# A change to a kernel

A Trainium2 kernel in raw Bass. Each change is traced through the code before it is run; then its result is given, and at the end why.

## The inputs

From the reference program:

~~~python
kernel_name = 'mk_lm_tower_d1_tok_ids1024_r4_4e2a29'
~~~

The reference program's inputs, by name, type and shape:

~~~text
x: int32 [4, 512]
L0_tok_weight: float32 [256, 50257]
L0_tok_bias: float32 [256]
L0_attn_x_r: float32 [1, 1, 256]
L0_attn_x_w: float32 [1, 1, 256]
L0_attn_x_k: float32 [1, 1, 256]
L0_attn_x_v: float32 [1, 1, 256]
L0_attn_x_a: float32 [1, 1, 256]
L0_attn_x_g: float32 [1, 1, 256]
L0_attn_w0: float32 [1, 1, 256]
L0_attn_w1: float32 [256, 64]
L0_attn_w2: float32 [64, 256]
L0_attn_a0: float32 [1, 1, 256]
L0_attn_a1: float32 [256, 64]
L0_attn_a2: float32 [64, 256]
L0_attn_v0: float32 [1, 1, 256]
L0_attn_v1: float32 [256, 32]
L0_attn_v2: float32 [32, 256]
L0_attn_g1: float32 [256, 128]
L0_attn_g2: float32 [128, 256]
L0_attn_k_k: float32 [1, 1, 256]
L0_attn_k_a: float32 [1, 1, 256]
L0_attn_r_k: float32 [4, 64]
L0_attn_Wr: float32 [256, 256]
L0_attn_Wk: float32 [256, 256]
L0_attn_Wv: float32 [256, 256]
L0_attn_Wo: float32 [256, 256]
L0_attn_ln_w: float32 [256]
L0_attn_ln_b: float32 [256]
L0_ffn_w_red: float32 [256, 16]
L0_ffn_wg: float32 [8, 16]
L0_ffn_W1: float32 [8, 256, 512]
L0_ffn_b1: float32 [8, 512]
L0_ffn_W2: float32 [8, 512, 256]
L0_ffn_b2: float32 [8, 256]
~~~

## The kernel

This version passes the check below. Parts that the changes do not touch are left out, as marked.

~~~python
from contextlib import ExitStack
import concourse.bass as bass
from concourse import mybir
F32 = mybir.dt.float32
U32 = mybir.dt.uint32
ALU = mybir.AluOpType
ACT = mybir.ActivationFunctionType
AX = mybir.AxisListType
B, T, C = 4, 512, 256
H, HS = 4, 64
L = 32
TILES = T // L
CH = 4
SLABS = TILES // CH
BLK = CH * B
NT = BLK * L
UN = 2 * CH * 2
E, HID, G = 8, 512, 16
HC = HID // 128
DECAY = -0.6065306597126334
LN_EPS, GN_EPS = 1e-5, 0.00064
VECS = ["x_r", "x_w", "x_k", "x_v", "x_a", "x_g", "w0", "a0", "v0", "k_k", "k_a", "r_k", "ln_w", "ln_b"]
CONSTS = [("ident", 128), ("ones_bd", 128), ("mean_bd", 128), ("strict_bd", 128), ("upto", L), ("pairs", L),
          ("eye", L), ("low", 4 * L), ("half", 2), ("iota", E)]
def build(nc, table, tokens, tok_bias, cvec, consts, W, w1, w2, a1, a2, v1, v2, g1, g2, w_red, wg, W1, b1, W2, b2, out):
    ctx = ExitStack()
    with ctx:
        def sem(name):
            return ctx.enter_context(nc.semaphore(name))
        at = [0]
        WORDS = 52000
        arena = ctx.enter_context(nc.sbuf_tensor("arena", [128, WORDS], F32))
        def carve(*dims):
            n = 1
            for d in dims:
                n *= d
            flat = arena[:, at[0]:at[0] + n]
            at[0] += n
            assert at[0] <= WORDS, at[0]
            if len(dims) == 1:
                return flat
            names = "abcdef"[:len(dims)]
            return flat.rearrange(f"p ({' '.join(names)}) -> p {' '.join(names)}",
                                  **{k: d for k, d in zip(names[:-1], dims[:-1])})
        res = carve(TILES, C)
        cst = {}
# ... lines 47 to 54 left out
        eps_ln = carve(1)
        eps_gn = carve(1)
        ids = carve(TILES).bitcast(U32)
        ident = cst["ident"]
        shared = at[0]
        bias_rows = carve(C)
        w_sb = {k: carve(2, C) for k in "rkvo"}
        w1_sb, a1_sb, v1_sb, g1_sb = carve(2, 64), carve(2, 64), carve(2, 32), carve(2, 128)
        w2_sb, a2_sb, v2_sb, g2_sb = carve(C), carve(C), carve(C), carve(C)
        xT = carve(2, CH + 1, B * L)
        def over(start, *dims):
            keep = at[0]
            at[0] = start
            buf = carve(*dims)
            at[0] = keep
            return buf
# ... lines 71 to 109 left out
        xn2 = carve(TILES, C)
        xT2 = carve(2, TILES * 128)
        red = carve(TILES * 128)
        logits, ex, onehot, picked = carve(TILES, E), carve(TILES, E), carve(TILES, E), carve(TILES, E)
        top, topf = carve(TILES, E), carve(TILES, E)
        topi = carve(TILES, E).bitcast(U32)
        esum, score = carve(TILES), carve(TILES)
        pickedT = carve(TILES * 128)
        wred_sb = carve(2, G)
        wg_sb, wgn, wgsq, wgT = carve(G), carve(G), carve(G), carve(E)
        wgs = carve(2)
        b1_sb = carve(E, HC)
        b2_sb = carve(C)
        W1_sb = [carve(2, HID) for _ in range(2)]
        W2_sb = [carve(HC, C) for _ in range(2)]
        hT = [carve(HC, NT) for _ in range(2)]
        ps = ctx.enter_context(nc.psum_tensor("ps", [128, 8, 512], F32))
        names = """consts_in weights_in ids_in rows_in ffn_in wexp_in0 wexp_in1 biased stats1_ok mom1_ok sd1_ok zeroed rstd1_ok
        xn_ok xT_ps xT_carry xT_ok xx_ok mix_ok  k_ps r_ps v_ps lv_ps lw_ps vg_ps la_ps w_ps lg_ps a_ps g_ps
        k_ok r_ok v_ok lv_ok lw_ok vg_ok la_ok w_ok lg_ok a_ok g_ok
        kk_ok sq_ok nrm_ps nrm_ok nmax_ok ninv_ok kkn_ok scan_ok prod_ok invp_ok t1_ok k2_ok rkr_ok rt_ps rtv_ok
        vd_ok vs_ok v2_ok vbd_ok ar_ok abd_ok bn_ok bbd_ok kbd_ok m_ps tok_ps tok_ok vcmp_ok
        masks_ok u0_ok x_ps x_ok t_ps t_ok u_ok ubd_ok
        w_ps_c w_ok_c sa_ps sa_ok sabd_ok s_ps y_ps s_sum s_ok sbd_ok yT_ok mean_ps yd_ok ysq_ok var_ps ysd_ok
        yinv_ok yz1 yz2 yz3 z_ok o_ps slab_ok
        stats2_ok mom2_ok sd2_ok rstd2_ok xn2_ok xT2_ps xT2_ok red_ps red_ok wgsq_ok wgsum_ok wgsd_ok wgmax_ok wginv_ok wgn_ok
        wgT_ps wgT_ok lg2_ps lg2_ok topv_ok topi_ok topf_ok onehot_ok dif_ok exp_ok esum_ok score_ok picked_ok
        pT_ps pT_ok b2_ps b2_ok h_ps h_ok o2_ps o2_ok  out_done""".split()
        s = {n: sem(n) for n in names}
        block = ctx.enter_context(nc.Block())
        def unit(p, c, b):
            return (p * CH + c) * 2 + b // 2
        @block.sync
        def _(sp):
            at_c = 0
            for name, width in CONSTS:
                sp.dma_start(cst[name], consts[:, at_c:at_c + width]).then_inc(s["consts_in"], 16)
                at_c += width
            sp.dma_start(cv, cvec[:, :]).then_inc(s["consts_in"], 16)
            sp.dma_start(bias_rows, tok_bias[:, :]).then_inc(s["consts_in"], 16)
            for n, key in enumerate("rkvo"):
                sp.dma_start(w_sb[key], W[n]).then_inc(s["weights_in"], 16)
            for dst, src in ((w1_sb, w1), (a1_sb, a1), (v1_sb, v1), (g1_sb, g1)):
                sp.dma_start(dst, src[:, :, :]).then_inc(s["weights_in"], 16)
            for dst, src, rows in ((w2_sb, w2, 64), (a2_sb, a2, 64), (v2_sb, v2, 32), (g2_sb, g2, 128)):
                sp.dma_start(dst[0:rows, :], src[:, :]).then_inc(s["weights_in"], 16)
            sp.wait_ge(s["slab_ok"], SLABS + 1)
            sp.dma_start(wred_sb, w_red[:, :, :]).then_inc(s["ffn_in"], 16)
            sp.dma_start(wg_sb[0:E, :], wg[:, :]).then_inc(s["ffn_in"], 16)
            sp.dma_start(b1_sb, b1[:, :, :]).then_inc(s["ffn_in"], 16)
            sp.dma_start(b2_sb[0:E, :], b2[:, :]).then_inc(s["ffn_in"], 16)
            for e in range(E):
                if e >= 2:
                    sp.wait_ge(s["o2_ps"], (e - 1) * TILES)
                sp.dma_start(W1_sb[e % 2], W1[e]).then_inc(s[f"wexp_in{e % 2}"], 16)
                sp.dma_start(W2_sb[e % 2], W2[e]).then_inc(s[f"wexp_in{e % 2}"], 16)
            for t in range(TILES):
                sp.wait_ge(s["o2_ok"], (E - 1) * TILES + t + 1)
                sp.dma_start(out[t], res[:, t, :]).then_inc(s["out_done"], 16)
            sp.wait_ge(s["out_done"], 16 * TILES)
        @block.gpsimd
        def _(pool):
            pool.dma_start(ids, tokens[:, :]).then_inc(s["ids_in"], 16)
            pool.wait_ge(s["ids_in"], 16)
            for t in range(TILES):
                pool.indirect_dma_start(out=res[:, t, :], out_offset=None, in_=table[:, :],
                                        in_offset=bass.IndirectOffsetOnAxis(ap=ids[:, t:t + 1], axis=0)
                                        ).then_inc(s["rows_in"], 16)
            with pool.Fori(0, SLABS) as i:
                n = i + 1
                pool.wait_ge(s["v_ok"], n)
                pool.wait_ge(s["slab_ok"], n)
                nc.gpsimd.tensor_tensor(v2nd, v, v, ALU.subtract).then_inc(s["vd_ok"], 1)
                pool.wait_ge(s["vd_ok"], n)
                pool.wait_ge(s["vg_ok"], n)
                nc.gpsimd.tensor_tensor(v2nd, v2nd, vgate, ALU.mult).then_inc(s["vs_ok"], 1)
                pool.wait_ge(s["vs_ok"], n)
                nc.gpsimd.tensor_tensor(v2nd, v2nd, v, ALU.add).then_inc(s["v2_ok"], 1)
        @block.scalar
        def _(act):
            act.wait_ge(s["mom1_ok"], 1)
            nc.scalar.activation(stdev, moments[:, :, 1], ACT.Sqrt, bias=eps_ln).then_inc(s["sd1_ok"], 1)
            act.wait_ge(s["zeroed"], 1)
            act.wait_ge(s["consts_in"], 16 * (len(CONSTS) + 2))
            with act.Fori(0, SLABS) as i:
                n = i + 1
                act.wait_ge(s["xT_ps"], n)
                nc.scalar.copy(xT[:, :, 0, :], xT[:, :, CH, :]).then_inc(s["xT_carry"], 1)
                act.wait_ge(s["xT_carry"], n)
                nc.scalar.copy(xT[:, :, 1:CH + 1, :], ps[:, 0:2, :].rearrange("p a (c t) -> p a c t", c=CH)).then_inc(s["xT_ok"], 1)
# ... lines 200 to 209 left out
                def sigmoid2(dst, bank, bias, ready, done):
                    act.wait_ge(s[ready], n)
                    nc.scalar.activation(dst[:, 0, :], ps[:, bank, :], ACT.Sigmoid, bias=vec[bias][:, 0:1])
                    nc.scalar.activation(dst[:, 1, :], ps[:, bank + 1, :], ACT.Sigmoid, bias=vec[bias][:, 1:2]).then_inc(s[done], 1)
# ... lines 214 to 272 left out
            act.wait_ge(s["wgsum_ok"], 1)
            nc.scalar.activation(wgs[0:E, 1:2], wgs[0:E, 0:1], ACT.Sqrt).then_inc(s["wgsd_ok"], 1)
            for t in range(0, TILES, CH):
                act.wait_ge(s["xT2_ps"], t // CH + 1)
                nc.scalar.copy(xT2[:, :, t * 128:(t + CH) * 128], ps[:, 0:2, :]).then_inc(s["xT2_ok"], 1)
            for t in range(SLABS):
                act.wait_ge(s["red_ps"], t + 1)
                nc.scalar.copy(red[0:G, t * NT:(t + 1) * NT], ps[0:G, 2 + t % 2, :]).then_inc(s["red_ok"], 1)
            act.wait_ge(s["dif_ok"], 1)
            nc.scalar.activation(ex, ex, ACT.Exp).then_inc(s["exp_ok"], 1)
            for e in range(E):
                for sl in range(SLABS):
                    g = e * SLABS + sl
                    if g >= 2:
                        act.wait_ge(s["o2_ps"], CH * (g - 1))
                    for m in range(HC):
                        act.wait_ge(s["h_ps"], g * HC + m + 1)
                        nc.scalar.activation(hT[g % 2][:, m, :], ps[:, m % 4, :], ACT.Gelu,
                                             bias=b1_sb[:, e, m:m + 1]).then_inc(s["h_ok"], 1)
        @block.vector
        def _(dve):
            V = nc.vector
            V.memset(eps_ln, LN_EPS)
            V.memset(eps_gn, GN_EPS).then_inc(s["slab_ok"], 1)
            V.memset(scan_keep, 1.0)
            V.memset(state, 0.0)
# ... lines 299 to 301 left out
            for buf in (a_bd, b_bd, k_bd, v_bd, u_bd):
                last = V.memset(buf, 0.0)
            last.then_inc(s["zeroed"], 1)
            dve.wait_ge(s["zeroed"], 1)
            V.memset(scan_keep.rearrange("p (b t) -> p b t", t=L)[:, :, 0:1], 0.0).then_inc(s["zeroed"], 1)
# ... lines 307 to 310 left out
                V.tensor_tensor(res[:, t, :], res[:, t, :], bias_rows, ALU.add).then_inc(s["biased"], 1)
# ... lines 312 to 321 left out
            with dve.Fori(0, SLABS) as i:
# ... lines 323 to 395 left out
                def per_unit(mask):
                    return mask.unsqueeze(1).broadcast_to([128, UN, L])
# ... lines 398 to 405 left out
                V.tensor_tensor(u_c, u_c, per_unit(cst["eye"]), ALU.add).then_inc(s["u_ok"], 1)
# ... lines 407 to 444 left out
                dve.wait_ge(s["yz2"], n)
                V.tensor_tensor(yd, yd, rtv, ALU.add).then_inc(s["yz3"], 1)
                dve.wait_ge(s["yz3"], n)
                V.tensor_tensor(tmp, yd, gate, ALU.mult).then_inc(s["z_ok"], 1)
                dve.wait_ge(s["o_ps"], n)
                rows = res[:, bass.ds(i * CH, CH), :].rearrange("p t c -> p (t c)")
                V.tensor_tensor(rows, ps[:, 4:6, :].rearrange("p a x -> p (a x)"), rows, ALU.add).then_inc(s["slab_ok"], 1)
            dve.wait_ge(s["slab_ok"], SLABS + 1)
            for t in range(TILES):
                V.bn_stats(stats[:, t, :], res[:, t, :]).then_inc(s["stats2_ok"], 1)
            for t in range(TILES):
                dve.wait_ge(s["stats2_ok"], t + 1)
                last = V.bn_aggr(moments[:, t, :], stats[:, t, :])
            last.then_inc(s["mom2_ok"], 1)
            dve.wait_ge(s["ffn_in"], 64)
            V.tensor_tensor(wgsq[0:E, :], wg_sb[0:E, :], wg_sb[0:E, :], ALU.mult).then_inc(s["wgsq_ok"], 1)
            dve.wait_ge(s["wgsq_ok"], 1)
            V.reduce_sum(wgs[0:E, 0:1], wgsq[0:E, :], axis=AX.X).then_inc(s["wgsum_ok"], 1)
            dve.wait_ge(s["sd2_ok"], 1)
            V.reciprocal(rstd, stdev).then_inc(s["rstd2_ok"], 1)
            dve.wait_ge(s["rstd2_ok"], 1)
            for t in range(TILES):
                V.tensor_scalar(xn2[:, t, :], res[:, t, :], moments[:, t, 0:1], rstd[:, t:t + 1],
                                ALU.subtract, ALU.mult).then_inc(s["xn2_ok"], 1)
            dve.wait_ge(s["wgsd_ok"], 1)
            V.tensor_scalar(wgs[0:E, 1:2], wgs[0:E, 1:2], 1e-4, None, ALU.max).then_inc(s["wgmax_ok"], 1)
            dve.wait_ge(s["wgmax_ok"], 1)
            V.reciprocal(wgs[0:E, 0:1], wgs[0:E, 1:2]).then_inc(s["wginv_ok"], 1)
            dve.wait_ge(s["wginv_ok"], 1)
            V.tensor_scalar(wgn[0:E, :], wg_sb[0:E, :], wgs[0:E, 0:1], None, ALU.mult).then_inc(s["wgn_ok"], 1)
            dve.wait_ge(s["wgT_ps"], 1)
            V.tensor_copy(wgT[0:G, :], ps[0:G, 4, 0:E]).then_inc(s["wgT_ok"], 1)
            dve.wait_ge(s["lg2_ps"], 1)
            V.tensor_copy(logits, ps[:, 5, 0:TILES * E].rearrange("p (t e) -> p t e", e=E)).then_inc(s["lg2_ok"], 1)
            dve.wait_ge(s["lg2_ok"], 1)
            for t in range(TILES):
                V.max(top[:, t, :], logits[:, t, :]).then_inc(s["topv_ok"], 1)
            for t in range(TILES):
                dve.wait_ge(s["topv_ok"], t + 1)
                last = V.max_index(topi[:, t, :], top[:, t, :], logits[:, t, :])
            last.then_inc(s["topi_ok"], 1)
            V.tensor_tensor(ex, logits, top[:, :, 0:1].broadcast_to([128, TILES, E]), ALU.subtract).then_inc(s["dif_ok"], 1)
            dve.wait_ge(s["topi_ok"], 1)
            V.tensor_copy(topf[:, :, 0:1], topi[:, :, 0:1]).then_inc(s["topf_ok"], 1)
            dve.wait_ge(s["topf_ok"], 1)
            V.tensor_tensor(onehot, cst["iota"].unsqueeze(1).broadcast_to([128, TILES, E]),
                            topf[:, :, 0:1].broadcast_to([128, TILES, E]), ALU.is_equal).then_inc(s["onehot_ok"], 1)
            dve.wait_ge(s["exp_ok"], 1)
            V.reduce_sum(esum, ex, axis=AX.X).then_inc(s["esum_ok"], 1)
            dve.wait_ge(s["esum_ok"], 1)
            V.reciprocal(score, esum).then_inc(s["score_ok"], 1)
            dve.wait_ge(s["score_ok"], 1)
            dve.wait_ge(s["onehot_ok"], 1)
            V.tensor_tensor(picked, onehot, score.unsqueeze(2).broadcast_to([128, TILES, E]), ALU.mult).then_inc(s["picked_ok"], 1)
            dve.wait_ge(s["picked_ok"], 1)
            for t in range(0, TILES, CH):
                dve.wait_ge(s["pT_ps"], t // CH + 1)
                V.tensor_copy(pickedT[0:E, t * 128:(t + CH) * 128], ps[0:E, 6, :]).then_inc(s["pT_ok"], 1)
            for t in range(TILES):
                dve.wait_ge(s["b2_ps"], t + 1)
                V.tensor_tensor(res[:, t, :], ps[:, 4 + t % 2, 0:C], res[:, t, :], ALU.add).then_inc(s["b2_ok"], 1)
            for e in range(E):
                for t in range(TILES):
                    g = e * TILES + t
                    dve.wait_ge(s["o2_ps"], g + 1)
                    if e == 0:
                        dve.wait_ge(s["b2_ok"], t + 1)
                    else:
                        dve.wait_ge(s["o2_ok"], g - TILES + 1)
                    V.scalar_tensor_tensor(out=res[:, t, :], in0=ps[:, 4 + g % 4, 0:C], scalar=picked[:, t, e:e + 1],
                                           in1=res[:, t, :], op0=ALU.mult, op1=ALU.add).then_inc(s["o2_ok"], 1)
        @block.tensor
        def _(pe):
            mm = nc.tensor.matmul
            pe.wait_ge(s["consts_in"], 16 * (len(CONSTS) + 2))
            pe.wait_ge(s["weights_in"], 16 * 12)
            pe.wait_ge(s["zeroed"], 1)
            with pe.Fori(0, SLABS) as i:
                n = i + 1
# ... lines 524 to 528 left out
                def full(w, src, bank):
                    for m in range(2):
                        for kt in range(2):
                            last = mm(ps[:, bank + m, :], w[:, kt, m * 128:(m + 1) * 128], src[:, kt, :], start=kt == 0, stop=kt == 1)
                    return last
                def down(w, src, bank, rows):
                    for kt in range(2):
                        last = mm(ps[0:rows, bank, :], w[:, kt, :], src[:, kt, :], start=kt == 0, stop=kt == 1)
                    return last
                def up(w, src, bank, rows):
                    for m in range(2):
                        last = mm(ps[:, bank + m, :], w[0:rows, m * 128:(m + 1) * 128], src[0:rows, :], start=True, stop=True)
                    return last
# ... lines 542 to 668 left out
                last.then_inc(s["o_ps"], 1)
            pe.wait_ge(s["slab_ok"], SLABS + 1)
            for t in range(0, TILES, CH):
                pe.wait_ge(s["xn2_ok"], t + CH)
                if t:
                    pe.wait_ge(s["xT2_ok"], t // CH)
                for p in range(2):
                    for c in range(CH):
                        last = nc.tensor.transpose(ps[:, p, c * 128:(c + 1) * 128], xn2[:, t + c, p * 128:(p + 1) * 128], ident)
                last.then_inc(s["xT2_ps"], 1)
            pe.wait_ge(s["ffn_in"], 64)
            for t in range(SLABS):
                pe.wait_ge(s["xT2_ok"], t + 1)
                if t >= 2:
                    pe.wait_ge(s["red_ok"], t - 1)
                for p in range(2):
                    last = mm(ps[0:G, 2 + t % 2, :], wred_sb[:, p, :], xT2[:, p, t * NT:(t + 1) * NT], start=p == 0, stop=p == 1)
                last.then_inc(s["red_ps"], 1)
            pe.wait_ge(s["wgn_ok"], 1)
            nc.tensor.transpose(ps[0:G, 4, 0:E], wgn[0:E, :], ident[0:E, 0:E]).then_inc(s["wgT_ps"], 1)
            pe.wait_ge(s["wgT_ok"], 1)
            pe.wait_ge(s["red_ok"], SLABS)
            for t in range(TILES):
                last = mm(ps[:, 5, t * E:(t + 1) * E], red[0:G, t * 128:(t + 1) * 128], wgT[0:G, :], start=True, stop=True)
            last.then_inc(s["lg2_ps"], 1)
            pe.wait_ge(s["picked_ok"], 1)
            for t in range(0, TILES, CH):
                if t:
                    pe.wait_ge(s["pT_ok"], t // CH)
                for c in range(CH):
                    last = nc.tensor.transpose(ps[0:E, 6, c * 128:(c + 1) * 128], picked[:, t + c, :], ident)
                last.then_inc(s["pT_ps"], 1)
            for t in range(TILES):
                pe.wait_ge(s["pT_ok"], t // CH + 1)
                if t >= 2:
                    pe.wait_ge(s["b2_ok"], t - 1)
                mm(ps[:, 4 + t % 2, 0:C], pickedT[0:E, t * 128:(t + 1) * 128], b2_sb[0:E, :], start=True, stop=True).then_inc(s["b2_ps"], 1)
            pe.wait_ge(s["b2_ok"], TILES)
            GROUPS = E * SLABS
            def hidden(g):
                e, sl = g // SLABS, g % SLABS
                if sl == 0:
                    pe.wait_ge(s[f"wexp_in{e % 2}"], 32 * (e // 2 + 1))
                for m in range(HC):
                    if g:
                        pe.wait_ge(s["h_ok"], (g - 1) * HC + m + 1)
                    for kt in range(2):
                        last = mm(ps[:, m, :], W1_sb[e % 2][:, kt, m * 128:(m + 1) * 128], xT2[:, kt, sl * NT:(sl + 1) * NT],
                                  start=kt == 0, stop=kt == 1)
                    last.then_inc(s["h_ps"], 1)
            def project(g):
                e, sl = g // SLABS, g % SLABS
                pe.wait_ge(s["h_ok"], (g + 1) * HC)
                for c in range(CH):
                    t = g * CH + c
                    if t >= 4:
                        pe.wait_ge(s["o2_ok"], t - 3)
                    for m in range(HC):
                        last = mm(ps[:, 4 + t % 4, 0:C], hT[g % 2][:, m, c * 128:(c + 1) * 128], W2_sb[e % 2][:, m, :],
                                  start=m == 0, stop=m == HC - 1)
                    last.then_inc(s["o2_ps"], 1)
            hidden(0)
            for g in range(1, GROUPS):
                hidden(g)
                project(g - 1)
            project(GROUPS - 1)
def kernel(**inputs):
    import numpy as np
    import concourse.bacc as bacc
    from concourse.bass_utils import run_bass_kernel_spmd
    a = {name: np.asarray(value) for name, value in inputs.items()}
    P = "L0_attn_"
    def two(w):
        return np.ascontiguousarray(w.reshape(2, 128, -1).transpose(1, 0, 2))
    row = np.arange(128)
    t = row % L
    col = np.arange(L)
    f = np.float32
    bd64 = (row[:, None] // 64 == row[None, :] // 64).astype(f)
    strict = (t[:, None] < col[None, :]).astype(f)
    low = [((t[:, None] // w == col[None, :] // w) & (t[:, None] % w >= w // 2) & (col[None, :] % w < w // 2)).astype(f)
           for w in (4, 8, 16, 32)]
    made = {
        "ident": np.eye(128, dtype=f), "ones_bd": bd64, "mean_bd": bd64 / f(HS),
        "strict_bd": ((row[:, None] // L == row[None, :] // L) & (t[:, None] < row[None, :] % L)).astype(f),
        "upto": (t[:, None] <= col[None, :]).astype(f),
        "pairs": strict * (t[:, None] // 2 == col[None, :] // 2).astype(f),
        "eye": (t[:, None] == col[None, :]).astype(f),
        "low": np.concatenate(low, axis=1),
        "half": (row[:, None] // L % 2 == np.arange(2)[None, :]).astype(f),
        "iota": np.broadcast_to(np.arange(E, dtype=f), (128, E)),
    }
    arrays = {
        "table": np.ascontiguousarray(a["L0_tok_weight"].T),
        "tokens": np.ascontiguousarray(a["x"].reshape(B, TILES, L).transpose(0, 2, 1).reshape(128, TILES)).view(np.uint32),
        "tok_bias": np.ascontiguousarray(np.broadcast_to(a["L0_tok_bias"], (128, C))),
        "cvec": np.ascontiguousarray(np.concatenate([a[P + v].reshape(2, 128).T for v in VECS], axis=1)),
        "consts": np.ascontiguousarray(np.concatenate([made[name] for name, _ in CONSTS], axis=1)),
        "W": np.stack([two(a[P + "W" + c]) for c in "rkvo"]),
        "w1": two(a[P + "w1"]), "w2": a[P + "w2"], "a1": two(a[P + "a1"]), "a2": a[P + "a2"],
        "v1": two(a[P + "v1"]), "v2": a[P + "v2"], "g1": two(a[P + "g1"]), "g2": a[P + "g2"],
        "w_red": two(a["L0_ffn_w_red"]), "wg": a["L0_ffn_wg"],
        "W1": np.ascontiguousarray(a["L0_ffn_W1"].reshape(E, 2, 128, HID).transpose(0, 2, 1, 3)),
        "b1": np.ascontiguousarray(a["L0_ffn_b1"].reshape(E, HC, 128).transpose(2, 0, 1)),
        "W2": np.ascontiguousarray(a["L0_ffn_W2"].reshape(E, HC, 128, C).transpose(0, 2, 1, 3)),
        "b2": a["L0_ffn_b2"],
    }
    arrays = {name: np.ascontiguousarray(value) for name, value in arrays.items()}
    nc = bacc.Bacc("TRN2", target_bir_lowering=False, num_devices=1)
    args = [nc.dram_tensor(name, value.shape, mybir.dt.from_np(value.dtype), kind="ExternalInput").ap()
            for name, value in arrays.items()]
    args.append(nc.dram_tensor("out", (TILES, 128, C), F32, kind="ExternalOutput").ap())
    build(nc, *args)
    got = run_bass_kernel_spmd(nc, [arrays], core_ids=[0]).results[0]["out"]
    return np.ascontiguousarray(np.asarray(got).reshape(TILES, B, L, C).transpose(1, 0, 2, 3).reshape(B, T, C))
~~~

## The check

Each version is built for the chip and then run in the instruction-level simulator with its race detector on. The run must end, and the outputs must be finite and agree with the reference within bounds. A version can fail by a data race, a semaphore race, a deadlock, NaN or inf, wrong values, a read of memory that it has not written, or a refusal by the build. The simulator fills memory that was never written with NaN and refuses most reads of bytes that still belong to an earlier tile.

## Change 1, to the kernel above

~~~diff
--- before.py
+++ after.py
@@ -17,12 +17,17 @@
 UN = 2 * CH * 2
 E, HID, G = 8, 512, 16
 HC = HID // 128
+ROUTE = """wgsq wgmax wginv lg2 topi topf count scan_t more start tiles end base passed start2 place place2 place3 owner owner2 esum""".split()
+SORTED = TILES + E
 DECAY = -0.6065306597126334
 LN_EPS, GN_EPS = 1e-5, 0.00064
 VECS = ["x_r", "x_w", "x_k", "x_v", "x_a", "x_g", "w0", "a0", "v0", "k_k", "k_a", "r_k", "ln_w", "ln_b"]
 CONSTS = [("ident", 128), ("ones_bd", 128), ("mean_bd", 128), ("strict_bd", 128), ("upto", L), ("pairs", L),
-          ("eye", L), ("low", 4 * L), ("half", 2), ("iota", E)]
-def build(nc, table, tokens, tok_bias, cvec, consts, W, w1, w2, a1, a2, v1, v2, g1, g2, w_red, wg, W1, b1, W2, b2, out):
+          ("eye", L), ("low", 4 * L), ("half", 2), ("iota", E),
+          ("before", 128), ("tile_rows", TILES), ("tile_no", SORTED)]
+def after(step):
+    return ROUTE.index(step) + 1
+def build(nc, table, tokens, tok_bias, cvec, consts, W, w1, w2, a1, a2, v1, v2, g1, g2, w_red, wg, W1, b1, W2, b2, sorted_x, sorted_o, out):
     ctx = ExitStack()
     with ctx:
         def sem(name):
@@ -55,6 +60,7 @@
         eps_ln = carve(1)
         eps_gn = carve(1)
         ids = carve(TILES).bitcast(U32)
+        zero_row = carve(C)
         ident = cst["ident"]
         shared = at[0]
         bias_rows = carve(C)
@@ -118,13 +124,27 @@
         wred_sb = carve(2, G)
         wg_sb, wgn, wgsq, wgT = carve(G), carve(G), carve(G), carve(E)
         wgs = carve(2)
-        b1_sb = carve(E, HC)
         b2_sb = carve(C)
-        W1_sb = [carve(2, HID) for _ in range(2)]
-        W2_sb = [carve(HC, C) for _ in range(2)]
-        hT = [carve(HC, NT) for _ in range(2)]
+        W1_sb = carve(E * 2 * HID)
+        W2_sb = carve(E * HC * C)
+        b1_sb = carve(E * HID)
+        ones_sb = carve(128)
+        keep_e = carve(E * TILES)
+        count, upto_t, start_t = carve(E, TILES), carve(E, TILES), carve(E, TILES)
+        more, tiles_e, end_e, base_e = carve(E, TILES), carve(E), carve(E), carve(E)
+        place_e, place_f = carve(TILES, E), carve(TILES)
+        place = carve(TILES).bitcast(U32)
+        passed, owner_f = carve(SORTED, E), carve(SORTED)
+        owner = carve(SORTED).bitcast(U32)
+        x_s = [carve(C) for _ in range(2)]
+        x_sT = [carve(2, 128) for _ in range(2)]
+        h_pre = [carve(HID) for _ in range(2)]
+        h_act = [carve(HID) for _ in range(2)]
+        hT = [carve(HC, 128) for _ in range(2)]
+        o_s = [carve(C) for _ in range(2)]
+        back = carve(TILES, C)
         ps = ctx.enter_context(nc.psum_tensor("ps", [128, 8, 512], F32))
-        names = """consts_in weights_in ids_in rows_in ffn_in wexp_in0 wexp_in1 biased stats1_ok mom1_ok sd1_ok zeroed rstd1_ok
+        names = """route consts_in weights_in ids_in rows_in ffn_in wexp_in0 wexp_in1 biased stats1_ok mom1_ok sd1_ok zeroed rstd1_ok
         xn_ok xT_ps xT_carry xT_ok xx_ok mix_ok  k_ps r_ps v_ps lv_ps lw_ps vg_ps la_ps w_ps lg_ps a_ps g_ps
         k_ok r_ok v_ok lv_ok lw_ok vg_ok la_ok w_ok lg_ok a_ok g_ok
         kk_ok sq_ok nrm_ps nrm_ok nmax_ok ninv_ok kkn_ok scan_ok prod_ok invp_ok t1_ok k2_ok rkr_ok rt_ps rtv_ok
@@ -132,9 +152,11 @@
         masks_ok u0_ok x_ps x_ok t_ps t_ok u_ok ubd_ok
         w_ps_c w_ok_c sa_ps sa_ok sabd_ok s_ps y_ps s_sum s_ok sbd_ok yT_ok mean_ps yd_ok ysq_ok var_ps ysd_ok
         yinv_ok yz1 yz2 yz3 z_ok o_ps slab_ok
-        stats2_ok mom2_ok sd2_ok rstd2_ok xn2_ok xT2_ps xT2_ok red_ps red_ok wgsq_ok wgsum_ok wgsd_ok wgmax_ok wginv_ok wgn_ok
-        wgT_ps wgT_ok lg2_ps lg2_ok topv_ok topi_ok topf_ok onehot_ok dif_ok exp_ok esum_ok score_ok picked_ok
-        pT_ps pT_ok b2_ps b2_ok h_ps h_ok o2_ps o2_ok  out_done""".split()
+        stats2_ok mom2_ok sd2_ok rstd2_ok xn2_ok xT2_ps xT2_ok red_ps red_ok  wgsum_ok wgsd_ok   wgn_ok
+        wgT_ps wgT_ok lg2_ps  topv_ok   onehot_ok dif_ok exp_ok  score_ok picked_ok
+        pT_ps pT_ok b2_ps b2_ok zero_ok cleared ffn_set wexp_in tot_ps
+                place_u    owner_u
+        scattered xs_in0 xs_in1 xsT_ps xsT_ok h_ps pre_ok act_ok hT_ps hT_ok o2_ps o2_ok o_out0 o_out1 back_in final_ok out_done""".split()
         s = {n: sem(n) for n in names}
         block = ctx.enter_context(nc.Block())
         def unit(p, c, b):
@@ -151,20 +173,37 @@
                 sp.dma_start(w_sb[key], W[n]).then_inc(s["weights_in"], 16)
             for dst, src in ((w1_sb, w1), (a1_sb, a1), (v1_sb, v1), (g1_sb, g1)):
                 sp.dma_start(dst, src[:, :, :]).then_inc(s["weights_in"], 16)
+            sp.wait_ge(s["zero_ok"], 1)
+            sp.dma_start(sorted_x.rearrange("(q p) c -> p q c", p=128),
+                         zero_row.unsqueeze(1).broadcast_to([128, SORTED, C])).then_inc(s["cleared"], 16)
             for dst, src, rows in ((w2_sb, w2, 64), (a2_sb, a2, 64), (v2_sb, v2, 32), (g2_sb, g2, 128)):
                 sp.dma_start(dst[0:rows, :], src[:, :]).then_inc(s["weights_in"], 16)
             sp.wait_ge(s["slab_ok"], SLABS + 1)
             sp.dma_start(wred_sb, w_red[:, :, :]).then_inc(s["ffn_in"], 16)
             sp.dma_start(wg_sb[0:E, :], wg[:, :]).then_inc(s["ffn_in"], 16)
-            sp.dma_start(b1_sb, b1[:, :, :]).then_inc(s["ffn_in"], 16)
             sp.dma_start(b2_sb[0:E, :], b2[:, :]).then_inc(s["ffn_in"], 16)
             for e in range(E):
-                if e >= 2:
-                    sp.wait_ge(s["o2_ps"], (e - 1) * TILES)
-                sp.dma_start(W1_sb[e % 2], W1[e]).then_inc(s[f"wexp_in{e % 2}"], 16)
-                sp.dma_start(W2_sb[e % 2], W2[e]).then_inc(s[f"wexp_in{e % 2}"], 16)
-            for t in range(TILES):
-                sp.wait_ge(s["o2_ok"], (E - 1) * TILES + t + 1)
+                sp.dma_start(W1_sb[:, e * 2 * HID:(e + 1) * 2 * HID], W1[e]).then_inc(s["wexp_in"], 16)
+                sp.dma_start(W2_sb[:, e * HC * C:(e + 1) * HC * C], W2[e]).then_inc(s["wexp_in"], 16)
+            sp.dma_start(b1_sb, b1[:, :]).then_inc(s["wexp_in"], 16)
+            sp.wait_ge(s["scattered"], 16 * TILES)
+            for q in range(2):
+                sp.dma_start(x_s[q], sorted_x[q * 128:(q + 1) * 128, :]).then_inc(s[f"xs_in{q}"], 16)
+            with sp.Fori(0, SORTED // 2 - 1) as j:
+                for b in range(2):
+                    q = 2 * j + b
+                    sp.wait_ge(s["xsT_ps"], q + 1)
+                    sp.dma_start(x_s[b], sorted_x[bass.ds((q + 2) * 128, 128), :]).then_inc(s[f"xs_in{b}"], 16)
+                for b in range(2):
+                    q = 2 * j + b
+                    sp.wait_ge(s["o2_ok"], q + 1)
+                    sp.dma_start(sorted_o[bass.ds(q * 128, 128), :], o_s[b]).then_inc(s[f"o_out{b}"], 16)
+            for b in range(2):
+                q = SORTED - 2 + b
+                sp.wait_ge(s["o2_ok"], q + 1)
+                sp.dma_start(sorted_o[q * 128:(q + 1) * 128, :], o_s[b]).then_inc(s[f"o_out{b}"], 16)
+            for t in range(TILES):
+                sp.wait_ge(s["final_ok"], t + 1)
                 sp.dma_start(out[t], res[:, t, :]).then_inc(s["out_done"], 16)
             sp.wait_ge(s["out_done"], 16 * TILES)
         @block.gpsimd
@@ -185,6 +224,18 @@
                 nc.gpsimd.tensor_tensor(v2nd, v2nd, vgate, ALU.mult).then_inc(s["vs_ok"], 1)
                 pool.wait_ge(s["vs_ok"], n)
                 nc.gpsimd.tensor_tensor(v2nd, v2nd, v, ALU.add).then_inc(s["v2_ok"], 1)
+            pool.wait_ge(s["cleared"], 16)
+            pool.wait_ge(s["place_u"], 1)
+            pool.wait_ge(s["xn2_ok"], TILES)
+            for t in range(TILES):
+                pool.indirect_dma_start(out=sorted_x[:, :], out_offset=bass.IndirectOffsetOnAxis(ap=place[:, t:t + 1], axis=0),
+                                        in_=xn2[:, t, :], in_offset=None).then_inc(s["scattered"], 16)
+            for b in range(2):
+                pool.wait_ge(s[f"o_out{b}"], 16 * (SORTED // 2))
+            for t in range(TILES):
+                pool.indirect_dma_start(out=back[:, t, :], out_offset=None, in_=sorted_o[:, :],
+                                        in_offset=bass.IndirectOffsetOnAxis(ap=place[:, t:t + 1], axis=0)
+                                        ).then_inc(s["back_in"], 16)
         @block.scalar
         def _(act):
             act.wait_ge(s["mom1_ok"], 1)
@@ -280,18 +331,33 @@
                 nc.scalar.copy(red[0:G, t * NT:(t + 1) * NT], ps[0:G, 2 + t % 2, :]).then_inc(s["red_ok"], 1)
             act.wait_ge(s["dif_ok"], 1)
             nc.scalar.activation(ex, ex, ACT.Exp).then_inc(s["exp_ok"], 1)
-            for e in range(E):
-                for sl in range(SLABS):
-                    g = e * SLABS + sl
-                    if g >= 2:
-                        act.wait_ge(s["o2_ps"], CH * (g - 1))
-                    for m in range(HC):
-                        act.wait_ge(s["h_ps"], g * HC + m + 1)
-                        nc.scalar.activation(hT[g % 2][:, m, :], ps[:, m % 4, :], ACT.Gelu,
-                                             bias=b1_sb[:, e, m:m + 1]).then_inc(s["h_ok"], 1)
+            def copy_x(q, b):
+                act.wait_ge(s["xsT_ps"], q + 1)
+                if not isinstance(q, int) or q >= 2:
+                    act.wait_ge(s["h_ps"], q - 1 if isinstance(q, int) else q + 0 - 1)
+                nc.scalar.copy(x_sT[b], ps[:, b, 0:256].rearrange("p (a t) -> p a t", a=2)).then_inc(s["xsT_ok"], 1)
+            def gelu_h(q, b):
+                act.wait_ge(s["pre_ok"], q + 1)
+                nc.scalar.activation(h_act[b], h_pre[b], ACT.Gelu).then_inc(s["act_ok"], 1)
+            def copy_h(q, b):
+                act.wait_ge(s["hT_ps"], q + 1)
+                nc.scalar.copy(hT[b], ps[:, 4 + b, :].rearrange("p (a t) -> p a t", a=HC)).then_inc(s["hT_ok"], 1)
+            copy_x(0, 0)
+            gelu_h(0, 0)
+            copy_x(1, 1)
+            copy_h(0, 0)
+            gelu_h(1, 1)
+            with act.Fori(0, SORTED // 2 - 1) as j:
+                for b in range(2):
+                    q = 2 * j + b + 1
+                    copy_x(q + 1, b)
+                    copy_h(q, 1 - b)
+                    gelu_h(q + 1, b)
+            copy_h(SORTED - 1, 1)
         @block.vector
         def _(dve):
             V = nc.vector
+            V.memset(zero_row, 0.0).then_inc(s["zero_ok"], 1)
             V.memset(eps_ln, LN_EPS)
             V.memset(eps_gn, GN_EPS).then_inc(s["slab_ok"], 1)
             V.memset(scan_keep, 1.0)
@@ -450,15 +516,19 @@
                 rows = res[:, bass.ds(i * CH, CH), :].rearrange("p t c -> p (t c)")
                 V.tensor_tensor(rows, ps[:, 4:6, :].rearrange("p a x -> p (a x)"), rows, ALU.add).then_inc(s["slab_ok"], 1)
             dve.wait_ge(s["slab_ok"], SLABS + 1)
+            V.memset(ones_sb, 1.0)
+            V.memset(keep_e, 1.0).then_inc(s["ffn_set"], 1)
+            dve.wait_ge(s["ffn_set"], 1)
+            V.memset(keep_e.rearrange("p (e t) -> p e t", t=TILES)[:, :, 0:1], 0.0).then_inc(s["ffn_set"], 1)
             for t in range(TILES):
                 V.bn_stats(stats[:, t, :], res[:, t, :]).then_inc(s["stats2_ok"], 1)
             for t in range(TILES):
                 dve.wait_ge(s["stats2_ok"], t + 1)
                 last = V.bn_aggr(moments[:, t, :], stats[:, t, :])
             last.then_inc(s["mom2_ok"], 1)
-            dve.wait_ge(s["ffn_in"], 64)
-            V.tensor_tensor(wgsq[0:E, :], wg_sb[0:E, :], wg_sb[0:E, :], ALU.mult).then_inc(s["wgsq_ok"], 1)
-            dve.wait_ge(s["wgsq_ok"], 1)
+            dve.wait_ge(s["ffn_in"], 48)
+            V.tensor_tensor(wgsq[0:E, :], wg_sb[0:E, :], wg_sb[0:E, :], ALU.mult).then_inc(s["route"], 1)
+            dve.wait_ge(s["route"], after("wgsq"))
             V.reduce_sum(wgs[0:E, 0:1], wgsq[0:E, :], axis=AX.X).then_inc(s["wgsum_ok"], 1)
             dve.wait_ge(s["sd2_ok"], 1)
             V.reciprocal(rstd, stdev).then_inc(s["rstd2_ok"], 1)
@@ -467,31 +537,67 @@
                 V.tensor_scalar(xn2[:, t, :], res[:, t, :], moments[:, t, 0:1], rstd[:, t:t + 1],
                                 ALU.subtract, ALU.mult).then_inc(s["xn2_ok"], 1)
             dve.wait_ge(s["wgsd_ok"], 1)
-            V.tensor_scalar(wgs[0:E, 1:2], wgs[0:E, 1:2], 1e-4, None, ALU.max).then_inc(s["wgmax_ok"], 1)
-            dve.wait_ge(s["wgmax_ok"], 1)
-            V.reciprocal(wgs[0:E, 0:1], wgs[0:E, 1:2]).then_inc(s["wginv_ok"], 1)
-            dve.wait_ge(s["wginv_ok"], 1)
+            V.tensor_scalar(wgs[0:E, 1:2], wgs[0:E, 1:2], 1e-4, None, ALU.max).then_inc(s["route"], 1)
+            dve.wait_ge(s["route"], after("wgmax"))
+            V.reciprocal(wgs[0:E, 0:1], wgs[0:E, 1:2]).then_inc(s["route"], 1)
+            dve.wait_ge(s["route"], after("wginv"))
             V.tensor_scalar(wgn[0:E, :], wg_sb[0:E, :], wgs[0:E, 0:1], None, ALU.mult).then_inc(s["wgn_ok"], 1)
             dve.wait_ge(s["wgT_ps"], 1)
             V.tensor_copy(wgT[0:G, :], ps[0:G, 4, 0:E]).then_inc(s["wgT_ok"], 1)
             dve.wait_ge(s["lg2_ps"], 1)
-            V.tensor_copy(logits, ps[:, 5, 0:TILES * E].rearrange("p (t e) -> p t e", e=E)).then_inc(s["lg2_ok"], 1)
-            dve.wait_ge(s["lg2_ok"], 1)
+            V.tensor_copy(logits, ps[:, 5, 0:TILES * E].rearrange("p (t e) -> p t e", e=E)).then_inc(s["route"], 1)
+            dve.wait_ge(s["route"], after("lg2"))
             for t in range(TILES):
                 V.max(top[:, t, :], logits[:, t, :]).then_inc(s["topv_ok"], 1)
             for t in range(TILES):
                 dve.wait_ge(s["topv_ok"], t + 1)
                 last = V.max_index(topi[:, t, :], top[:, t, :], logits[:, t, :])
-            last.then_inc(s["topi_ok"], 1)
+            last.then_inc(s["route"], 1)
             V.tensor_tensor(ex, logits, top[:, :, 0:1].broadcast_to([128, TILES, E]), ALU.subtract).then_inc(s["dif_ok"], 1)
-            dve.wait_ge(s["topi_ok"], 1)
-            V.tensor_copy(topf[:, :, 0:1], topi[:, :, 0:1]).then_inc(s["topf_ok"], 1)
-            dve.wait_ge(s["topf_ok"], 1)
+            dve.wait_ge(s["route"], after("topi"))
+            V.tensor_copy(topf[:, :, 0:1], topi[:, :, 0:1]).then_inc(s["route"], 1)
+            dve.wait_ge(s["route"], after("topf"))
             V.tensor_tensor(onehot, cst["iota"].unsqueeze(1).broadcast_to([128, TILES, E]),
                             topf[:, :, 0:1].broadcast_to([128, TILES, E]), ALU.is_equal).then_inc(s["onehot_ok"], 1)
+            dve.wait_ge(s["ffn_set"], 2)
+            dve.wait_ge(s["tot_ps"], 1)
+            V.tensor_copy(count, ps[:, 4, 128:256].rearrange("p (t e) -> p e t", e=E)).then_inc(s["route"], 1)
+            dve.wait_ge(s["route"], after("count"))
+            V.tensor_tensor_scan(upto_t.rearrange("p e t -> p (e t)"), keep_e, count.rearrange("p e t -> p (e t)"), 0.0,
+                                 ALU.mult, ALU.add).then_inc(s["route"], 1)
+            dve.wait_ge(s["route"], after("scan_t"))
+            V.tensor_tensor(more, cst["tile_rows"].unsqueeze(1).broadcast_to([128, E, TILES]),
+                            upto_t[:, :, TILES - 1:TILES].broadcast_to([128, E, TILES]), ALU.is_lt).then_inc(s["route"], 1)
+            V.tensor_tensor(start_t, upto_t, count, ALU.subtract).then_inc(s["route"], 1)
+            dve.wait_ge(s["route"], after("more"))
+            V.reduce_sum(tiles_e, more, axis=AX.X).then_inc(s["route"], 1)
+            dve.wait_ge(s["route"], after("tiles"))
+            V.tensor_tensor_scan(end_e, ones_sb[:, 0:E], tiles_e, 0.0, ALU.mult, ALU.add).then_inc(s["route"], 1)
+            dve.wait_ge(s["route"], after("end"))
+            V.tensor_tensor(base_e, end_e, tiles_e, ALU.subtract).then_inc(s["route"], 1)
+            V.tensor_tensor(passed, end_e.unsqueeze(1).broadcast_to([128, SORTED, E]),
+                            cst["tile_no"].unsqueeze(2).broadcast_to([128, SORTED, E]), ALU.is_le).then_inc(s["route"], 1)
+            dve.wait_ge(s["route"], after("base"))
+            V.scalar_tensor_tensor(out=start_t, in0=base_e.unsqueeze(2).broadcast_to([128, E, TILES]), scalar=128.0, in1=start_t,
+                                   op0=ALU.mult, op1=ALU.add).then_inc(s["route"], 1)
+            dve.wait_ge(s["route"], after("start2"))
+            V.tensor_tensor(place_e, ps[:, 4, 0:128].rearrange("p (t e) -> p t e", e=E), start_t.rearrange("p e t -> p t e"),
+                            ALU.add).then_inc(s["route"], 1)
+            dve.wait_ge(s["route"], after("place"))
+            V.tensor_tensor(place_e, place_e, onehot, ALU.mult).then_inc(s["route"], 1)
+            dve.wait_ge(s["route"], after("place2"))
+            V.reduce_sum(place_f, place_e, axis=AX.X).then_inc(s["route"], 1)
+            dve.wait_ge(s["route"], after("place3"))
+            V.tensor_copy(place, place_f).then_inc(s["place_u"], 1)
+            dve.wait_ge(s["route"], after("passed"))
+            V.reduce_sum(owner_f, passed, axis=AX.X).then_inc(s["route"], 1)
+            dve.wait_ge(s["route"], after("owner"))
+            V.tensor_scalar(owner_f, owner_f, float(E - 1), None, ALU.min).then_inc(s["route"], 1)
+            dve.wait_ge(s["route"], after("owner2"))
+            V.tensor_copy(owner, owner_f).then_inc(s["owner_u"], 1)
             dve.wait_ge(s["exp_ok"], 1)
-            V.reduce_sum(esum, ex, axis=AX.X).then_inc(s["esum_ok"], 1)
-            dve.wait_ge(s["esum_ok"], 1)
+            V.reduce_sum(esum, ex, axis=AX.X).then_inc(s["route"], 1)
+            dve.wait_ge(s["route"], after("esum"))
             V.reciprocal(score, esum).then_inc(s["score_ok"], 1)
             dve.wait_ge(s["score_ok"], 1)
             dve.wait_ge(s["onehot_ok"], 1)
@@ -503,16 +609,34 @@
             for t in range(TILES):
                 dve.wait_ge(s["b2_ps"], t + 1)
                 V.tensor_tensor(res[:, t, :], ps[:, 4 + t % 2, 0:C], res[:, t, :], ALU.add).then_inc(s["b2_ok"], 1)
-            for e in range(E):
-                for t in range(TILES):
-                    g = e * TILES + t
-                    dve.wait_ge(s["o2_ps"], g + 1)
-                    if e == 0:
-                        dve.wait_ge(s["b2_ok"], t + 1)
-                    else:
-                        dve.wait_ge(s["o2_ok"], g - TILES + 1)
-                    V.scalar_tensor_tensor(out=res[:, t, :], in0=ps[:, 4 + g % 4, 0:C], scalar=picked[:, t, e:e + 1],
-                                           in1=res[:, t, :], op0=ALU.mult, op1=ALU.add).then_inc(s["o2_ok"], 1)
+            def pre(q, b):
+                e = dve.value_load(owner[0:1, bass.ds(q, 1)], min_val=0, max_val=E - 1)
+                dve.wait_ge(s["h_ps"], q + 1)
+                V.tensor_tensor(h_pre[b], ps[:, 2 + b, :], b1_sb[:, bass.ds(e * HID, HID)], ALU.add).then_inc(s["pre_ok"], 1)
+            def result(q, b):
+                dve.wait_ge(s["o2_ps"], q + 1)
+                if not isinstance(q, int) or q >= 2:
+                    dve.wait_ge(s[f"o_out{b}"], 16 * (q // 2) if isinstance(q, int) else (q - b) * 8)
+                V.tensor_copy(o_s[b], ps[:, 6 + b, 0:C]).then_inc(s["o2_ok"], 1)
+            dve.wait_ge(s["wexp_in"], 16 * (2 * E + 1))
+            dve.wait_ge(s["owner_u"], 1)
+            pre(0, 0)
+            pre(1, 1)
+            result(0, 0)
+            pre(2, 0)
+            result(1, 1)
+            with dve.Fori(1, SORTED // 2 - 1) as j:
+                for b in range(2):
+                    q = 2 * j + b
+                    pre(q + 1, 1 - b)
+                    result(q, b)
+            pre(SORTED - 1, 1)
+            result(SORTED - 2, 0)
+            result(SORTED - 1, 1)
+            for t in range(TILES):
+                dve.wait_ge(s["back_in"], 16 * (t + 1))
+                V.scalar_tensor_tensor(out=res[:, t, :], in0=back[:, t, :], scalar=score[:, t:t + 1], in1=res[:, t, :],
+                                       op0=ALU.mult, op1=ALU.add).then_inc(s["final_ok"], 1)
         @block.tensor
         def _(pe):
             mm = nc.tensor.matmul
@@ -676,7 +800,7 @@
                     for c in range(CH):
                         last = nc.tensor.transpose(ps[:, p, c * 128:(c + 1) * 128], xn2[:, t + c, p * 128:(p + 1) * 128], ident)
                 last.then_inc(s["xT2_ps"], 1)
-            pe.wait_ge(s["ffn_in"], 64)
+            pe.wait_ge(s["ffn_in"], 48)
             for t in range(SLABS):
                 pe.wait_ge(s["xT2_ok"], t + 1)
                 if t >= 2:
@@ -691,6 +815,11 @@
             for t in range(TILES):
                 last = mm(ps[:, 5, t * E:(t + 1) * E], red[0:G, t * 128:(t + 1) * 128], wgT[0:G, :], start=True, stop=True)
             last.then_inc(s["lg2_ps"], 1)
+            pe.wait_ge(s["onehot_ok"], 1)
+            pe.wait_ge(s["wgT_ok"], 1)
+            mm(ps[:, 4, 0:128], cst["before"], onehot.rearrange("p t e -> p (t e)"), start=True, stop=True)
+            mm(ps[:, 4, 128:256], ones_sb, onehot.rearrange("p t e -> p (t e)"), start=True, stop=True).then_inc(s["tot_ps"], 1)
+            pe.wait_ge(s["route"], after("place"))
             pe.wait_ge(s["picked_ok"], 1)
             for t in range(0, TILES, CH):
                 if t:
@@ -704,34 +833,53 @@
                     pe.wait_ge(s["b2_ok"], t - 1)
                 mm(ps[:, 4 + t % 2, 0:C], pickedT[0:E, t * 128:(t + 1) * 128], b2_sb[0:E, :], start=True, stop=True).then_inc(s["b2_ps"], 1)
             pe.wait_ge(s["b2_ok"], TILES)
-            GROUPS = E * SLABS
-            def hidden(g):
-                e, sl = g // SLABS, g % SLABS
-                if sl == 0:
-                    pe.wait_ge(s[f"wexp_in{e % 2}"], 32 * (e // 2 + 1))
+            pe.wait_ge(s["wexp_in"], 16 * (2 * E + 1))
+            def up_x(q, b):
+                pe.wait_ge(s[f"xs_in{b}"], 16 * (q // 2 + 1) if isinstance(q, int) else (q - b) * 8 + 16)
+                if not isinstance(q, int) or q >= 2:
+                    pe.wait_ge(s["xsT_ok"], q - 1)
+                for p in range(2):
+                    last = nc.tensor.transpose(ps[:, b, p * 128:(p + 1) * 128], x_s[b][:, p * 128:(p + 1) * 128], ident)
+                last.then_inc(s["xsT_ps"], 1)
+            def up_h(q, b):
+                e = pe.value_load(owner[0:1, bass.ds(q, 1)], min_val=0, max_val=E - 1)
+                pe.wait_ge(s["xsT_ok"], q + 1)
+                if not isinstance(q, int) or q >= 2:
+                    pe.wait_ge(s["pre_ok"], q - 1)
+                for p in range(2):
+                    last = mm(ps[:, 2 + b, :], x_sT[b][:, p, :], W1_sb[:, bass.ds(e * (2 * HID) + p * HID, HID)], start=p == 0, stop=p == 1)
+                last.then_inc(s["h_ps"], 1)
+            def turn_h(q, b):
+                pe.wait_ge(s["act_ok"], q + 1)
+                if not isinstance(q, int) or q >= 2:
+                    pe.wait_ge(s["hT_ok"], q - 1)
                 for m in range(HC):
-                    if g:
-                        pe.wait_ge(s["h_ok"], (g - 1) * HC + m + 1)
-                    for kt in range(2):
-                        last = mm(ps[:, m, :], W1_sb[e % 2][:, kt, m * 128:(m + 1) * 128], xT2[:, kt, sl * NT:(sl + 1) * NT],
-                                  start=kt == 0, stop=kt == 1)
-                    last.then_inc(s["h_ps"], 1)
-            def project(g):
-                e, sl = g // SLABS, g % SLABS
-                pe.wait_ge(s["h_ok"], (g + 1) * HC)
-                for c in range(CH):
-                    t = g * CH + c
-                    if t >= 4:
-                        pe.wait_ge(s["o2_ok"], t - 3)
-                    for m in range(HC):
-                        last = mm(ps[:, 4 + t % 4, 0:C], hT[g % 2][:, m, c * 128:(c + 1) * 128], W2_sb[e % 2][:, m, :],
-                                  start=m == 0, stop=m == HC - 1)
-                    last.then_inc(s["o2_ps"], 1)
-            hidden(0)
-            for g in range(1, GROUPS):
-                hidden(g)
-                project(g - 1)
-            project(GROUPS - 1)
+                    last = nc.tensor.transpose(ps[:, 4 + b, m * 128:(m + 1) * 128], h_act[b][:, m * 128:(m + 1) * 128], ident)
+                last.then_inc(s["hT_ps"], 1)
+            def down_h(q, b):
+                e = pe.value_load(owner[0:1, bass.ds(q, 1)], min_val=0, max_val=E - 1)
+                pe.wait_ge(s["hT_ok"], q + 1)
+                if not isinstance(q, int) or q >= 2:
+                    pe.wait_ge(s["o2_ok"], q - 1)
+                for m in range(HC):
+                    last = mm(ps[:, 6 + b, 0:C], hT[b][:, m, :], W2_sb[:, bass.ds(e * (HC * C) + m * C, C)], start=m == 0, stop=m == HC - 1)
+                last.then_inc(s["o2_ps"], 1)
+            pe.wait_ge(s["owner_u"], 1)
+            up_x(0, 0)
+            up_h(0, 0)
+            up_x(1, 1)
+            up_h(1, 1)
+            turn_h(0, 0)
+            down_h(0, 0)
+            with pe.Fori(0, SORTED // 2 - 1) as j:
+                for b in range(2):
+                    q = 2 * j + b + 1
+                    up_x(q + 1, b)
+                    up_h(q + 1, b)
+                    turn_h(q, 1 - b)
+                    down_h(q, 1 - b)
+            turn_h(SORTED - 1, 1)
+            down_h(SORTED - 1, 1)
 def kernel(**inputs):
     import numpy as np
     import concourse.bacc as bacc
@@ -756,6 +904,9 @@
         "eye": (t[:, None] == col[None, :]).astype(f),
         "low": np.concatenate(low, axis=1),
         "half": (row[:, None] // L % 2 == np.arange(2)[None, :]).astype(f),
+        "before": (row[:, None] < row[None, :]).astype(f),
+        "tile_rows": np.broadcast_to(128 * np.arange(TILES, dtype=f), (128, TILES)),
+        "tile_no": np.broadcast_to(np.arange(SORTED, dtype=f), (128, SORTED)),
         "iota": np.broadcast_to(np.arange(E, dtype=f), (128, E)),
     }
     arrays = {
@@ -769,7 +920,7 @@
         "v1": two(a[P + "v1"]), "v2": a[P + "v2"], "g1": two(a[P + "g1"]), "g2": a[P + "g2"],
         "w_red": two(a["L0_ffn_w_red"]), "wg": a["L0_ffn_wg"],
         "W1": np.ascontiguousarray(a["L0_ffn_W1"].reshape(E, 2, 128, HID).transpose(0, 2, 1, 3)),
-        "b1": np.ascontiguousarray(a["L0_ffn_b1"].reshape(E, HC, 128).transpose(2, 0, 1)),
+        "b1": np.ascontiguousarray(np.broadcast_to(a["L0_ffn_b1"].reshape(1, E * HID), (128, E * HID))),
         "W2": np.ascontiguousarray(a["L0_ffn_W2"].reshape(E, HC, 128, C).transpose(0, 2, 1, 3)),
         "b2": a["L0_ffn_b2"],
     }
@@ -777,6 +928,7 @@
     nc = bacc.Bacc("TRN2", target_bir_lowering=False, num_devices=1)
     args = [nc.dram_tensor(name, value.shape, mybir.dt.from_np(value.dtype), kind="ExternalInput").ap()
             for name, value in arrays.items()]
+    args += [nc.dram_tensor(name, (SORTED * 128, C), F32, kind="Internal").ap() for name in ("sorted_x", "sorted_o")]
     args.append(nc.dram_tensor("out", (TILES, 128, C), F32, kind="ExternalOutput").ap())
     build(nc, *args)
     got = run_bass_kernel_spmd(nc, [arrays], core_ids=[0]).results[0]["out"]
~~~

### Trace

1. Hunks, in order.
 - `ROUTE`, `SORTED` = 24, three constants and `after()` are added. Two DRAM tensors join the signature.
 - `zero_row` is carved before `shared`. The FFN carve now holds all experts' weights and the routing buffers.
 - Semaphores: `route` replaces seven; `scattered`, `xs_in0/1`, `o_out0/1`, `back_in` and others are added.
 - SP clears `sorted_x`, loads all weights, streams 24 tiles in and out, then writes `out`.
 - Pool scatters `xn2` and later gathers `back`.
 - ACT, DVE and PE get a per-tile pipeline on banks 0-7.
 - DVE gets routing arithmetic and a final combine. Host arrays follow.

2. `route`. Increments in DVE program order: wgsq 1, wgmax 2, wginv 3, lg2 4, topi 5, topf 6, count 7, scan_t 8, more 9, start 10, tiles 11, end 12, base 13, passed 14, start2 15, place 16, place2 17, place3 18, owner 19, owner2 20, esum 21. This equals the list. Could `start` satisfy the wait for `more` (9)? Both come from VectorE, whose queue the Trainium skill calls strict FIFO, and `more` is issued first. The in-place `start_t` waits for 15 or its predecessors: its inputs are 10 and 13, and it waits for 13. Closed.

3. Routing values. `before` has row < col, so the matmul gives the count of earlier rows in a tile; `ones_sb` gives the tile total. `more` counts multiples of 128 below the expert total, which is a ceiling. At most 16 + 7 = 23 tiles are used, below 24. `owner` is clipped to 7. `place` is unique and below 3072. Values are exact in fp32.

4. Bank 4. The second `start=True` matmul, at columns 128:256, clears bits but keeps the data at 0:128, and nothing accumulates there. DVE reads 0:128 at `place`; PE waits `after("place")` before going on to banks 6 and then 4. `ones_sb` is memset on DVE well before `onehot_ok`, which PE awaits. Closed.

5. DRAM clearing. `zero_row` is memset with `zero_ok`; SP waits for it, and Pool waits `cleared` 16 before scattering. SP waits `scattered` 256, the total of all sixteen DMAs, before the first load. Padding rows are zero. Closed by the total wait.

6. Pipeline first trips. PE: up_x0, up_h0, up_x1, up_h1, turn0, down0, then up_x2 with `xs_in0` 32. SP at j=0 waits `xsT_ps` 1 and loads tile 2, then tile 3, then waits `o2_ok` 1 and 2. DVE runs pre0, pre1, result0, pre2, result1. ACT runs copy_x0, gelu0, copy_x1, copy_h0, gelu1. Each need is met by an earlier item: gelu0 needs pre0, which needs up_h0; result1 needs down1, which precedes up_x3. No cycle.

7. Middle trip, PE j=5, b=0: q=11, so up_x(12) waits `xs_in0` 12*8+16 = 112, the seventh load of that parity. Last trip j=10, b=1: up_x(23), then turn and down 22; tile 23 follows the loop. DVE `Fori(1, 11)` covers result 2..21 and pre 3..22, with the tail covering the rest. ACT covers copy_x to 23. Parities agree.

8. Buffer reuse. `x_s`: `xsT_ps`. `x_sT`: `h_ps` q-1. `h_pre[b]` at pre(q): `h_ps` q+1 follows turn_h(q-2) on PE, which awaited `act_ok` q-1. `h_act`: gelu(q+1) follows copy_h(q), which waited `hT_ps` q+1. `hT`: turn_h(q) follows down_h(q-1), and matmuls complete in program order by the Trainium skill. `o_s`: `o_out{b}` 16j before result 2j+b. PSUM banks 0/1, 2/3, 4/5 and 6/7 have `xsT_ok`, `pre_ok`, `hT_ok` and `o2_ok` waits. All close.

9. DMA counts in the pipeline. On `xs_in0` a second load is issued only after `xsT_ps`, so after the first was awaited; one is in flight per semaphore. `o_out{b}` likewise, since result(q+2) awaits store q. `wexp_in` waits for 16*17, the total. `ffn_in` 48 is three loads. Closed.

10. `back_in`. Pool issues, with no wait between,
 `pool.indirect_dma_start(out=back[:, t, :], ...).then_inc(s["back_in"], 16)` for t = 0..15. DVE runs
 `dve.wait_ge(s["back_in"], 16 * (t + 1))` and then reads `back[:, t, :]`.
 Does 16 mean gather 0 has landed? Sixteen engines each post +1, and up to sixteen gathers are in flight on the one semaphore. Twelve increments of gather 0 and four of gather 1 also make 16. The Trainium skill's DMA text describes this: with two DMAs sharing a semaphore, the wait for the k-th can pass before it has fully landed, and one queue does not order completion. Only the last wait, 256, equals the total. Waits at t = 0..14 can be met by different increments. Does another wait order gather 0 before t=0? DVE's preceding waits are `o2_ps` and `o_out`, all before the gathers are issued. Nothing closes it.

11. Other totals: `scattered`, `out_done` and `cleared` wait for totals only. The wait on `rows_in` is in left-out lines and gives no evidence either way.

12. Build points. `W1_sb[:, ...]` is [128, 1024] while `W1[e]` is [128, 2, 512]; element counts are equal, and whether the builder takes unequal ranks cannot be read here. Semaphores number about 150; the core has 256, of which some are reserved. Space: the FFN carve is about 43,900 words and the persistent part about 5,500, if the carve restarts at `shared` (that line is left out), under 52000. GpSimd touches no PSUM, and each VectorE instruction has at most one PSUM input.

13. Final reads. `res` is ordered after `b2_ok` through PE's wait for TILES and then `h_ps`; `score` through `score_ok`. Only `back` is left unguarded.

14. Weighing. Routing arithmetic, pipeline order and buffer reuse hold. The one open place is step 10: partial waits on `back_in` over sixteen concurrent gathers, where increments of a later gather can satisfy the wait for an earlier one. The forecast is a semaphore race at the final combine. The remaining doubt is whether gathers on a single Pool queue are treated as completing in order, and the unequal ranks of step 12.

Verdict before the run: it fails with a semaphore race (chance of passing: 27 in 100).

### Result

The version failed with a semaphore race.

~~~text
SemaphoreRace: DVE (I-1341) waits for semaphore $247 back_in >= 16, which can be met by Pool (I-313) (incremented it to 16) and also by Pool (I-355) (incremented it to 240): on hardware the wait may pass after either.
~~~

## Trying a fix

Step 10 found this fault. DVE's I-1341 is the `t = 0` wait, `back_in >= 16`; Pool's I-313 brings the count to 16 and I-355, another gather, to 240. A wait for all sixteen gathers, 256, is needed before the first read of `back`.

~~~diff
--- before.py
+++ after.py
@@ -634,6 +634,6 @@
             result(SORTED - 2, 0)
             result(SORTED - 1, 1)
-            for t in range(TILES):
-                dve.wait_ge(s["back_in"], 16 * (t + 1))
+            dve.wait_ge(s["back_in"], 16 * TILES)
+            for t in range(TILES):
                 V.scalar_tensor_tensor(out=res[:, t, :], in0=back[:, t, :], scalar=score[:, t:t + 1], in1=res[:, t, :],
                                        op0=ALU.mult, op1=ALU.add).then_inc(s["final_ok"], 1)
~~~

Sixteen gathers add 16 each, so 256 is reached only when all have landed, and no later increment exists. Pool waits for nothing that the combine produces, so no cycle arises. `scattered` already uses a total, while `xs_in` and `o_out` keep one DMA in flight per semaphore. No space or semaphore is added. The remaining risk is a second race or a wrong value that the first message hid. Chance of passing: 85 in 100.

The patched version passed the check.

The run confirms that waiting for all sixteen gathers closes the race and that the first message hid no second fault that this check finds; the patched version was not run on a chip. The patch cures the fault: `back` is read after its total. It gives up the overlap of the first combines with the later gathers, which a semaphore per group of gathers would keep. The scatter, expert pipeline and gather of the change stay.

## Why change 1 failed

The rule is in the Trainium skill's DMA text: a semaphore shared by DMAs in flight can pass an intermediate value before the earlier DMA has fully landed. Before the change DVE combined straight from PSUM on `o2_ps`, which in-order matmuls raise. A chip could be harmed too: the skill reports stale partitions on trn2 from this sharing, and `res` could be formed from unlanded `back` rows. How often is not run.

The trace in hindsight. Step 10 decided it, and the patched version bears it out.

One phrase of step 2 is loose: "waits for 15 or its predecessors". The in-place `start_t` waits `after("base")`, which is 13, and its own increment makes 15; the same sentence then gives 13, so the closure stands.

Step 14's doubt about one Pool queue completing in order is settled for this checker. Step 12's doubt about `W1_sb` and `W1[e]` having unequal ranks is settled for the build, since the patched version passed with those lines. Step 12's space sum and step 11's remark on `rows_in` rested on left-out lines, and both said so.

To carry over. When several DMAs are issued without waits between them onto one semaphore, check that each consumer waits for the total of everything that can have been issued on it before the wait passes. If a consumer needs earlier pieces sooner, check that each piece or group has its own semaphore, or that the later ones are issued only after the wait for the earlier ones.
